# Deferring the gate transpose and the output-bias product of the routing into the next pair's first steps, with dedicated gate buffers and a moved recurrence

A Trainium2 kernel in raw Bass, reviewed for correctness before it was run.

## The reference

~~~python
import numpy as np
import jax
import jax.numpy as jnp
def _softmax(x, axis=-1):
    return jax.nn.softmax(x, axis=axis)
def _gelu(x):
    return jax.nn.gelu(x, approximate=True)
def _silu(x):
    return jax.nn.silu(x)
def _sigmoid(x):
    return jax.nn.sigmoid(x)
def _layernorm(x, axis=-1, eps=1e-05):
    m = jnp.mean(x, axis=axis, keepdims=True)
    v = jnp.var(x, axis=axis, keepdims=True)
    return (x - m) / jnp.sqrt(v + eps)
def _scatter_add(tgt, idx, src, axis=0):
    return tgt.at[idx].add(src)
def _segment_sum(src, seg, n):
    return jax.ops.segment_sum(src, seg, n)
kernel_name = 'mk_decoder_postln_d1_seqx_r4_3c8a14'
def setup_inputs(seed: int=0):
    np.random.seed(seed)
    _w = jnp.asarray
    def _rec_inputs():
        import jax
        import jax.numpy as jnp
        _rk = jax.random.key(seed)
        x = -0.0003929 + 0.9999 * jax.random.normal(jax.random.fold_in(_rk, 1), (16, 128, 256), jnp.float32)
        _lenS = 128 - jax.random.randint(jax.random.fold_in(_rk, 7), (16,), 0, max(1, 128 // 4) + 1, jnp.int32)
        _lenS2 = 128 - jax.random.randint(jax.random.fold_in(_rk, 8), (16,), 0, max(1, 128 // 4) + 1, jnp.int32)
        _ctx_1024P = jax.random.normal(jax.random.fold_in(_rk, 11), (16, 16, 256), jnp.float32)
        _ctx_1024c = jax.random.dirichlet(jax.random.fold_in(_rk, 511), 0.3 * jnp.ones((16,), jnp.float32), (16, 128))
        _ctx_1024t = jnp.einsum('bsk,bkd->bsd', _ctx_1024c, _ctx_1024P)
        _ctx_1024t = _ctx_1024t * jax.lax.rsqrt(jnp.mean(jnp.square(_ctx_1024t)) + 1e-12) * 0.953939
        ctx_1024 = 2.81802e-05 + 1.00001 * (_ctx_1024t + 0.3 * jax.random.normal(jax.random.fold_in(_rk, 611), (16, 128, 256), jnp.float32))
        return (x, ctx_1024)
    x, ctx_1024 = _rec_inputs()
    def _L0_attn_setup():
        import jax, jax.numpy as jnp
        import numpy as np
        EMBED = 256
        N_HEAD = 16
        HEAD_DIM = EMBED // N_HEAD
        key = jax.random.key(seed)
        ks = jax.random.split(key, 9)
        def xavier(k, shape, fan_in, fan_out):
            bound = float(np.sqrt(6.0 / (fan_in + fan_out)))
            return jax.random.uniform(k, shape, jnp.float32, -bound, bound)
        x = jax.random.normal(ks[0], (4, 512, EMBED), jnp.float32)
        wq = xavier(ks[1], (N_HEAD, EMBED, HEAD_DIM), EMBED, HEAD_DIM)
        wk = xavier(ks[2], (N_HEAD, EMBED, HEAD_DIM), EMBED, HEAD_DIM)
        wv = xavier(ks[3], (N_HEAD, EMBED, HEAD_DIM), EMBED, HEAD_DIM)
        bq = jnp.zeros((N_HEAD, 1, HEAD_DIM), jnp.float32)
        bk = jnp.zeros((N_HEAD, 1, HEAD_DIM), jnp.float32)
        bv = jnp.zeros((N_HEAD, 1, HEAD_DIM), jnp.float32)
        bnd = 1.0 / float(np.sqrt(EMBED))
        wo = jax.random.uniform(ks[4], (EMBED, EMBED), jnp.float32, -bnd, bnd)
        bo = jax.random.uniform(ks[5], (EMBED,), jnp.float32, -bnd, bnd)
        return {'x': x, 'wq': wq, 'bq': bq, 'wk': wk, 'bk': bk, 'wv': wv, 'bv': bv, 'wo': wo, 'bo': bo}
    _L0_attn_all = _L0_attn_setup()
    _L0_attn_in = {k: v for k, v in _L0_attn_all.items() if k in ('wq', 'bq', 'wk', 'bk', 'wv', 'bv', 'wo', 'bo')}
    del _L0_attn_all
    def _L0_xattn_setup():
        import jax, jax.numpy as jnp
        import numpy as np
        B, T, D = (8, 512, 256)
        key = jax.random.key(seed)
        k1, k2, k3, k4 = jax.random.split(key, 4)
        k = jax.random.normal(k1, (B, T, D), dtype=jnp.float32)
        v = jax.random.normal(k2, (B, T, D), dtype=jnp.float32)
        w = jax.random.uniform(k3, (D,), dtype=jnp.float32, minval=0.0005, maxval=0.008)
        u = 0.1 * jax.random.normal(k4, (D,), dtype=jnp.float32)
        return {'k': k, 'v': v, 'w': w, 'u': u}
    _L0_xattn_all = _L0_xattn_setup()
    _L0_xattn_in = {k: v for k, v in _L0_xattn_all.items() if k in ('w', 'u')}
    del _L0_xattn_all
    def _L0_ffn_setup():
        import jax, jax.numpy as jnp
        import numpy as np
        B, S, H, E, K, F = (4, 512, 256, 8, 128, 1024)
        key = jax.random.key(seed)
        k0, k1, k2, k3 = jax.random.split(key, 4)
        sc = lambda d: 1.0 / np.sqrt(d).astype(np.float32)
        return {'x': jax.random.normal(k0, (B, S, H), jnp.float32), 'Wg': jax.random.normal(k1, (E, H), jnp.float32) * sc(H), 'W1': jax.random.normal(k2, (E, H, F), jnp.float32) * sc(H), 'b1': jnp.zeros((E, F), jnp.float32), 'W2': jax.random.normal(k3, (E, F, H), jnp.float32) * sc(F), 'b2': jnp.zeros((E, H), jnp.float32)}
    _L0_ffn_all = _L0_ffn_setup()
    _L0_ffn_in = {k: v for k, v in _L0_ffn_all.items() if k in ('Wg', 'W1', 'b1', 'W2', 'b2')}
    del _L0_ffn_all
    return {'x': x, 'ctx_1024': ctx_1024, 'L0_attn_wq': _L0_attn_in['wq'], 'L0_attn_bq': _L0_attn_in['bq'], 'L0_attn_wk': _L0_attn_in['wk'], 'L0_attn_bk': _L0_attn_in['bk'], 'L0_attn_wv': _L0_attn_in['wv'], 'L0_attn_bv': _L0_attn_in['bv'], 'L0_attn_wo': _L0_attn_in['wo'], 'L0_attn_bo': _L0_attn_in['bo'], 'L0_xattn_w': _L0_xattn_in['w'], 'L0_xattn_u': _L0_xattn_in['u'], 'L0_ffn_Wg': _L0_ffn_in['Wg'], 'L0_ffn_W1': _L0_ffn_in['W1'], 'L0_ffn_b1': _L0_ffn_in['b1'], 'L0_ffn_W2': _L0_ffn_in['W2'], 'L0_ffn_b2': _L0_ffn_in['b2']}
def reference(x, ctx_1024, L0_attn_wq, L0_attn_bq, L0_attn_wk, L0_attn_bk, L0_attn_wv, L0_attn_bv, L0_attn_wo, L0_attn_bo, L0_xattn_w, L0_xattn_u, L0_ffn_Wg, L0_ffn_W1, L0_ffn_b1, L0_ffn_W2, L0_ffn_b2):
    import jax
    import jax.numpy as jnp
    def _L0_attn_ref(x, wq, bq, wk, bk, wv, bv, wo, bo):
        import jax, jax.numpy as jnp
        import numpy as np
        EMBED = 256
        N_HEAD = 16
        HEAD_DIM = EMBED // N_HEAD
        q = jnp.einsum('bsd,hde->bhse', x, wq) + bq
        k = jnp.einsum('bsd,hde->bhse', x, wk) + bk
        v = jnp.einsum('bsd,hde->bhse', x, wv) + bv
        scale = 1.0 / jnp.sqrt(jnp.asarray(q.shape[-1], q.dtype))
        scores = jax.nn.softmax(jnp.einsum('bhse,bhte->bhst', q, k) * scale, axis=-1)
        att = jnp.einsum('bhst,bhte->bhse', scores, v)
        b, h, s, e = att.shape
        att = att.transpose(0, 2, 1, 3).reshape(b, s, h * e)
        return att @ wo.T + bo
    def _L0_xattn_ref(k, v, w, u):
        import jax, jax.numpy as jnp
        import numpy as np
        B, T, D = (8, 512, 256)
        Tn = k.shape[-2]
        kt = jnp.moveaxis(k, -2, 0)
        vt = jnp.moveaxis(v, -2, 0)
        ed = jnp.exp(-w)
        eg = jnp.exp(w)
        def step(carry, xs):
            A, Bm = carry
            kk, vv, t = xs
            out = A + jnp.exp(u + kk) * (vv * Bm + jnp.maximum(t - 1.0, 0.0))
            inc = jnp.where(t == 0.0, 0.0, 1.0)
            A = ed * A + inc * jnp.exp(kk) * vv
            Bm = eg * Bm + inc * jnp.exp(-kk)
            return ((A, Bm), out)
        A0 = jnp.zeros_like(kt[0])
        B0 = jnp.zeros_like(kt[0])
        ts = jnp.arange(Tn, dtype=k.dtype)
        (_, _), out = jax.lax.scan(step, (A0, B0), (kt, vt, ts))
        return jnp.moveaxis(out, 0, -2)
    def _L0_ffn_ref(x, Wg, W1, b1, W2, b2):
        import jax, jax.numpy as jnp
        import numpy as np
        B, S, H, E, K, F = (4, 512, 256, 8, 128, 1024)
        b, s, h = x.shape
        logits = jnp.einsum('bsh,eh->bse', x, Wg)
        Sm = jnp.swapaxes(jax.nn.softmax(logits, axis=-1), 1, 2)
        G, I = jax.lax.top_k(Sm, K)
        ex = jnp.take_along_axis(x[:, None, :, :], I[..., None], axis=2)
        h1 = jax.nn.gelu(jnp.einsum('bekh,ehf->bekf', ex, W1) + b1[None, :, None, :])
        out = jnp.einsum('bekf,efh->bekh', h1, W2) + b2[None, :, None, :]
        out = G[..., None] * out
        new_x = jnp.zeros_like(x).at[jnp.arange(b)[:, None, None], I].add(out)
        return new_x
    x = _layernorm(x + _L0_attn_ref(x, L0_attn_wq, L0_attn_bq, L0_attn_wk, L0_attn_bk, L0_attn_wv, L0_attn_bv, L0_attn_wo, L0_attn_bo), axis=-1)
    x = _layernorm(x + _L0_xattn_ref(x, ctx_1024, L0_xattn_w, L0_xattn_u), axis=-1)
    x = _layernorm(x + _L0_ffn_ref(x, L0_ffn_Wg, L0_ffn_W1, L0_ffn_b1, L0_ffn_W2, L0_ffn_b2), axis=-1)
    return x
_drawn_inputs = setup_inputs
def setup_inputs(seed=0):
    import zlib
    import numpy as np
    out = dict(_drawn_inputs(seed))
    spreads = {'L0_attn_bq': (0.0, 0.368),
     'L0_attn_bk': (0.0, 0.8),
     'L0_attn_bv': (0.0, 0.276),
     'L0_ffn_b1': (0.0, 0.1),
     'L0_ffn_b2': (0.0, 0.1)}
    factors = {'L0_attn_bo': 2.894}
    for name, (base, spread) in spreads.items():
        noise = np.random.default_rng([zlib.crc32(name.encode()), seed]).standard_normal(out[name].shape)
        drawn = base * np.exp(spread * noise) if base else spread * noise
        out[name] = jnp.asarray(drawn.astype(out[name].dtype))
    for name, factor in factors.items():
        out[name] = (out[name] * factor).astype(out[name].dtype)
    return out
~~~

## The kernel before

This version passed the check below.

Parts that the change does not touch are left out, as marked.

~~~python
from contextlib import ExitStack
import concourse.bass as bass
from concourse import mybir
F32 = mybir.dt.float32
F32R = mybir.dt.float32r
F16 = mybir.dt.float16
BF16 = mybir.dt.bfloat16
ALU = mybir.AluOpType
ACT = mybir.ActivationFunctionType
AX_X = mybir.AxisListType.X
P = 128
EPS = 1e-5
def decoder_layer(nc, x, ctx_in, wq, wk, wv, wo, cols, bv, bo, wg, w1, b1, w2, b2, out):
    B, S, D = x.shape
    E, _, F = w1.shape
    H = 16
    DH = D // H
    C = D // P
    HC = H // C
    HQ = HC // 2
    FC = F // P
    G = FC // 2
    PAIR = 2
    NPAIR = B // PAIR
    TOK = PAIR * S
    BOTH = 2 * TOK
    VW = DH + 1
    QUADS = PAIR * C * 2
    UNITS = PAIR * C
    SLOTS = 2 * G
    RING = 4
    PW = C * F // G
    assert S == P and C == 2 and DH == 16 and BOTH == 512 and NPAIR * PAIR == B
    assert SLOTS * E > ROUTE_STEP[-1] and E % 2 == 0
    with ExitStack() as ctx:
        def sb(name, shape, dt=F32):
            return ctx.enter_context(nc.sbuf_tensor(name, shape, dt))
        def sem(name):
            return ctx.enter_context(nc.semaphore(name))
# ... lines 40 to 85 left out
        spare = sb("spare", [P, 5])
        var_eps = sb("var_eps", [P, 3, PAIR])
        rstd = sb("rstd", [P, 3, PAIR])
        y1t = sb("y1t", [P, C, PAIR, S])
        ctx_t = sb("ctx_t", [P, C, PAIR, S])
        exp_k = sb("exp_k", [P, C, PAIR, S])
        exp_uk = sb("exp_uk", [P, C, PAIR, S])
        inc_a = sb("inc_a", [P, C, PAIR, S])
        inc_b = sb("inc_b", [P, C, PAIR, S])
        x2 = sb("x2", [P, PAIR, D])
        next_hi = sb("next_hi", [P, C, TOK], F32R)
        next_lo = sb("next_lo", [P, C, TOK], F32R)
        x2t_hi = sb("x2t_hi", [P, C, TOK], F32R)
        x2t_lo = sb("x2t_lo", [P, C, TOK], F32R)
        logits = sb("logits", [P, PAIR, E])
        route_exps = sb("route_exps", [P, PAIR, E])
        route_max = sb("route_max", [P, PAIR])
        route_sum = sb("route_sum", [P, PAIR])
        route_inv = sb("route_inv", [P, PAIR])
        next_gate = sb("next_gate", [P, PAIR, E])
        gate = sb("gate", [P, PAIR, E])
        w1_raw = sb("w1_raw", [P, 2, C * F])
        w2_raw = sb("w2_raw", [P, 2, C * F])
        w1_hi = sb("w1_hi", [P, C * F], F32R)
        w1_lo = sb("w1_lo", [P, C * F], F32R)
        w2_hi = sb("w2_hi", [P, C * F], F32R)
        w2_lo = sb("w2_lo", [P, C * F], F32R)
        h_all = sb("h_all", [P, RING, BOTH])
        h_hi = sb("h_hi", [P, G, BOTH], F32R)
        h_lo = sb("h_lo", [P, G, BOTH], F32R)
        acc = sb("acc", [P, PAIR, D])
        projections = w2_raw[:, 1].rearrange("p (i c d) -> p i c d", i=4, c=C)
        w1h = w1_hi[:].rearrange("p (c f) -> p c f", c=C)
        w1l = w1_lo[:].rearrange("p (c f) -> p c f", c=C)
        w2h = w2_hi[:].rearrange("p (c d) -> p c d", c=FC)
        w2l = w2_lo[:].rearrange("p (c d) -> p c d", c=FC)
        gt_hi = xt_hi[:].rearrange("p c n -> p (c n)")[0:E, 0:TOK]
        gt_lo = xt_lo[:].rearrange("p c n -> p (c n)")[0:E, 0:TOK]
        logits_t = exp_uk[:].rearrange("p c j t -> p (c j t)")[:, 0:TOK]
        scan_a, scan_b = inc_a, inc_b
        mix = exp_k[:]
        up_ps = [ctx.enter_context(nc.psum_tensor(f"up_ps{i}", [P, BOTH], F32)) for i in range(2)]
        down_ps = [ctx.enter_context(nc.psum_tensor(f"down_ps{i}", [P, 512], F32)) for i in range(2)]
        bank = [ctx.enter_context(nc.psum_tensor(f"bank{i}", [P, 512], F32)) for i in range(4)]
        def group(w, g):
            return w.rearrange("p (c f) -> p c f", c=C)[:, :, g * F // G:(g + 1) * F // G]
        def by_chunk(t):
            return t[:].rearrange("p (c n) -> p c n", c=C)
        def by_head(t):
            return t[:].rearrange("p (h t) -> p h t", h=HQ)
        def by_tile(t):
            return t[:].rearrange("p (j d) -> p j d", j=PAIR)
        def by_cjt(t):
# ... lines 139 to 227 left out
        CONSTS = 8
# ... lines 229 to 291 left out
        def _(pe):
            def product(ps, hi, lo, rhs_hi, rhs_lo, first=True, last=True):
                nc.tensor.matmul(ps, hi, rhs_hi, start=first, stop=False)
                nc.tensor.matmul(ps, hi, rhs_lo, start=False, stop=False)
# ... lines 296 to 326 left out
            def turn_probs(p, u):
                if u == 0 and not first(p):
                    pe.wait_ge(x2_ready, p)
                for i in range(2):
                    g = 2 * u + i
                    pe.wait_ge(probs_ready, QUADS * p + (g + 1))
                    for h in range(HQ):
                        mm = nc.tensor.transpose(by_head(bank[2 + i])[:, h, :], probs[:, u % 2, i, h, :], ident[:])
                    mm.then_inc(pt_ps, 1)
            def weigh_values(p, u):
                c, j = divmod(u, PAIR)
# ... lines 338 to 341 left out
                for i in range(2):
                    pe.wait_ge(pt_ready, QUADS * p + (2 * u + i + 1))
                    for h in range(HQ):
# ... lines 345 to 351 left out
                        nc.tensor.matmul(ps, lo, v_hi[:, j, head, :], start=False, stop=False)
                        mm = nc.tensor.matmul(ps, lo, v_mid[:, j, head, :], start=False, stop=True)
                    mm.then_inc(pv_ps, 1)
            def attend(p, s):
                if s == X_STEP:
                    pe.wait_ge(x_loaded, 16 * (p + 1))
                    turn(by_chunk(bank[0]), x_in).then_inc(xt_ps, 1)
                if s == QK_STEP:
                    if first(p):
                        pe.wait_ge(proj_ready, 2)
                    else:
                        pe.wait_ge(ctx_t_ready, p)
                    pe.wait_ge(xt_ready, p + 1)
                    project(by_chunk(bank[1])[:, 0, :], 0, 0)
                    project(by_chunk(bank[1])[:, 1, :], 0, 1).then_inc(q_ps, 1)
                    project(by_chunk(bank[2])[:, 0, :], 1, 0)
                    project(by_chunk(bank[2])[:, 1, :], 1, 1).then_inc(k_ps, 1)
                if s == V_STEP:
                    if first(p):
                        pe.wait_ge(proj_ready, 4)
                    else:
                        pe.wait_ge(y1_sum, p)
                    project_rows(by_tile(bank[3])[:, 0, :], 2, 0)
                    project_rows(by_tile(bank[3])[:, 1, :], 2, 1).then_inc(v_ps, 1)
                if s == SCORE_STEP[0]:
                    pe.wait_ge(q_ready, p + 1)
                    if not first(p):
                        pe.wait_ge(exps_ready, p)
                for u in range(UNITS):
                    if s == SCORE_STEP[u]:
                        scores(p, u)
                    if s == TURN_STEP[u]:
                        turn_probs(p, u)
                    if s == VALUE_STEP[u]:
                        weigh_values(p, u)
                if s == ATT_STEP:
                    pe.wait_ge(att_ready, UNITS * (p + 1))
                    turn(by_chunk(bank[2]), att).then_inc(att_t_ps, 1)
                if s == WO_STEP:
                    pe.wait_ge(att_t_ready, p + 1)
                    project_rows(by_tile(bank[3])[:, 0, :], 3, 0)
                    project_rows(by_tile(bank[3])[:, 1, :], 3, 1).then_inc(wo_ps, 1)
                if s == CTX_STEP:
                    pe.wait_ge(ctx_loaded, 16 * (p + 1))
                    turn(by_chunk(bank[1]), ctx_sb).then_inc(ctx_t_ps, 1)
                if s == Y1_STEP:
                    pe.wait_ge(y1_ready, p + 1)
                    turn(by_chunk(bank[0]), y1).then_inc(y1t_ps, 1)
                if s == BACK_STEP:
                    pe.wait_ge(mix_ready, p + 1)
                    for j in range(PAIR):
                        for c in range(C):
                            mm = nc.tensor.transpose(by_tile(bank[2])[:, j, c * P:(c + 1) * P], mix[:, c, j, :], ident[:])
                    mm.then_inc(x2_ps, 1)
            def route(b, part):
                if part == 0:
                    pe.wait_ge(x2_ready, b + 1)
                    for c in range(C):
                        for t in range(PAIR):
                            mm = nc.tensor.transpose(bank[c][:, t * S:(t + 1) * S], x2[:, t, c * P:(c + 1) * P], ident[:])
                        mm.then_inc(x2t_ps, 1)
                if part == 1:
                    if first(b):
                        pe.wait_ge(dve_setup, DVE_SETUP)
                    pe.wait_ge(x2t_ready, C * (b + 1))
                    for kc in range(C):
                        mm = product(bank[2][:, 0:TOK], wg_hi[:, kc, :], wg_lo[:, kc, :],
                                     next_hi[:, kc, :], next_lo[:, kc, :], kc == 0, kc == C - 1)
                    mm.then_inc(logits_t_ps, 1)
                if part == 2:
                    pe.wait_ge(logits_t_ready, b + 1)
                    for t in range(PAIR):
                        mm = nc.tensor.transpose(bank[3][:, t * P:(t + 1) * P], logits_t[:, t * S:(t + 1) * S], ident[:])
                    mm.then_inc(logits_ps, 1)
                if part == 4:
                    pe.wait_ge(gate_ready, b + 1)
                    for t in range(PAIR):
                        mm = nc.tensor.transpose(bank[2][0:E, t * S:(t + 1) * S], next_gate[:, t, :], ident[:])
                    mm.then_inc(gate_t_ps, 1)
                if part == 5:
                    pe.wait_ge(gate_t_ready, b + 1)
                    for t in range(PAIR):
                        rows = slice(t * S, (t + 1) * S)
                        mm = product(by_tile(bank[0])[:, t, :], gt_hi[:, rows], gt_lo[:, rows], b2_hi[:], b2_lo[:])
                    mm.then_inc(b2_ps, 1)
            def up(n, g):
                pe.wait_ge(w1_ready, G * n + (g + 1))
                if g >= 2:
                    pe.wait_ge(gelu_done, G * n + (g - 1))
                for k in range(2):
                    cols = slice((2 * g + k) * P, (2 * g + k + 1) * P)
                    for kc in range(C):
                        mm = product(up_ps[g % 2][:, k * TOK:(k + 1) * TOK], w1h[:, kc, cols], w1l[:, kc, cols],
                                     x2t_hi[:, kc, :], x2t_lo[:, kc, :], kc == 0, kc == C - 1)
                mm.then_inc(up_done, 1)
            def down(n, g):
                pe.wait_ge(w2_ready, G * n + (g + 1))
                pe.wait_ge(h_ready, G * n + (g + 1))
                for k in range(2):
                    c = 2 * g + k
                    for t in range(PAIR):
                        cols = slice(k * TOK + t * S, k * TOK + (t + 1) * S)
                        mm = product(down_ps[t][:, 0:D], h_hi[:, g, cols], h_lo[:, g, cols],
                                     w2h[:, c, :], w2l[:, c, :], c == 0, c == FC - 1)
                        if c == FC - 1:
                            mm.then_inc(down_done, 1)
            def expert(n, g):
                if g < G:
                    up(n, g)
                else:
                    down(n, g - G)
            pe.wait_ge(masks_made, MASKS)
            for s in ALL_STEPS:
                attend(0, s)
                if s in ROUTE_STEP:
                    route(0, ROUTE_STEP.index(s))
            with pe.Fori(0, NPAIR - 1) as b:
                pe.wait_ge(x2t_moved, b * 2 + 2)
                for e in range(E):
                    for g in range(SLOTS):
                        s = e * SLOTS + g
                        expert(b * E + e, g)
                        if s == X_STEP:
                            pe.wait_ge(x2_biased, b + 1)
                        attend(b + 1, s)
                        if s in ROUTE_STEP:
                            route(b + 1, ROUTE_STEP.index(s))
            pe.wait_ge(x2t_moved, 2 * NPAIR)
            with pe.Fori(0, E) as e:
                for g in range(SLOTS):
                    expert(e + (NPAIR - 1) * E, g)
        @block.scalar
        def _(act):
            def attend(p, s):
                if s == X_STEP:
                    act.wait_ge(xt_ps, p + 1)
                    nc.scalar.activation(xt_hi[:], by_chunk(bank[0]), ACT.Copy).then_inc(xt_hi_ready, 1)
                if s == QK_STEP:
                    act.wait_ge(q_ps, p + 1)
                    for dst in (q_all, q_hi):
                        for c in range(C):
                            a = nc.scalar.activation(dst[:, c, :], by_chunk(bank[1])[:, c, :], ACT.Identity,
                                                     bias=bq_scaled[:, c:c + 1], scale=DH ** -0.5)
                    a.then_inc(q_hi_ready, 1)
                    act.wait_ge(k_ps, p + 1)
                    for dst in (k_both[:, 0], k_hi):
                        for c in range(C):
# ... lines 499 to 501 left out
                for u in range(UNITS):
                    if s == EXP_STEP[u]:
                        for i in range(2):
                            act.wait_ge(shifted, QUADS * p + (2 * u + i + 1))
                            nc.scalar.activation(probs[:, u % 2, i], probs[:, u % 2, i], ACT.Exp).then_inc(probs_ready, 1)
                    if s == TURN_STEP[u]:
                        for i in range(2):
                            g = 2 * u + i
                            act.wait_ge(pt_ps, QUADS * p + (g + 1))
                            if u > 0:
                                act.wait_ge(pv_ps, QUADS * p + (g - 1))
                            nc.scalar.activation(pt_hi[:, i], by_head(bank[2 + i]), ACT.Copy).then_inc(pt_hi_ready, 1)
                if s == ATT_STEP:
                    act.wait_ge(att_t_ps, p + 1)
                    nc.scalar.activation(xt_hi[:], by_chunk(bank[2]), ACT.Copy).then_inc(att_hi_ready, 1)
                if s == CTX_STEP:
                    act.wait_ge(ctx_t_ps, p + 1)
                    nc.scalar.activation(ctx_t[:], by_cjt(bank[1]), ACT.Copy).then_inc(ctx_t_ready, 1)
                if s == XEXP_STEP:
                    act.wait_ge(y1t_ps, p + 1)
                    k = by_cjt(bank[0])
                    nc.scalar.activation(exp_k[:], k, ACT.Exp)
# ... lines 524 to 527 left out
                    a.then_inc(exps_ready, 1)
            def route(b, part):
                if part == 0:
                    for c in range(C):
                        act.wait_ge(x2t_ps, C * b + (c + 1))
                        nc.scalar.activation(next_hi[:, c, :], bank[c][:, 0:TOK], ACT.Copy).then_inc(x2t_hi_ready, 1)
                if part == 1:
                    act.wait_ge(logits_t_ps, b + 1)
                    nc.scalar.activation(logits_t, bank[2][:, 0:TOK], ACT.Copy).then_inc(logits_t_ready, 1)
                if part == 3:
                    act.wait_ge(route_step, 4 * b + 2)
                    nc.scalar.activation(route_exps[:], logits[:], ACT.Exp).then_inc(route_exp, 1)
                if part == 4:
                    act.wait_ge(gate_t_ps, b + 1)
                    nc.scalar.activation(gt_hi, bank[2][0:E, 0:TOK], ACT.Copy).then_inc(gate_hi_ready, 1)
            def hidden_hi(n, g):
                act.wait_ge(gelu_done, G * n + (g + 1))
                nc.scalar.activation(h_hi[:, g, :], h_all[:, g, :], ACT.Copy).then_inc(h_hi_ready, 1)
            def hidden(n, e, g):
                act.wait_ge(up_done, G * n + (g + 1))
                for k in range(2):
                    bias = (b1_all[:, e * FC + 2 * g + k:e * FC + 2 * g + k + 1] if isinstance(e, int)
# ... lines 550 to 559 left out
            def split_projection(i):
                nc.scalar.activation(proj_hi[:, i], projections[:, i], ACT.Copy).then_inc(proj_hi_ready, 1)
            act.wait_ge(proj_loaded, 16 * 4)
            split_projection(0)
            split_projection(1)
            attend(0, X_STEP)
            split_projection(2)
            split_projection(3)
            act.wait_ge(consts_loaded, 16 * CONSTS)
            nc.scalar.activation(bq_scaled[:], bqk[:, 0, :], ACT.Copy, scale=DH ** -0.5).then_inc(act_setup, 1)
            nc.scalar.activation(b2_hi[:], b2_raw[:], ACT.Copy).then_inc(act_setup, 1)
            act.wait_ge(dve_setup, 1)
            nc.scalar.activation(wg_hi[:, :, 0:E], wg_raw[:], ACT.Copy).then_inc(act_setup, 1)
            act.wait_ge(act_setup, 3)
            for s in ALL_STEPS[X_STEP + 1:]:
                attend(0, s)
                if s == V_STEP:
                    nc.scalar.activation(decay[:, 0, :], wu[:, 0, :], ACT.Exp, scale=-1.0)
                    nc.scalar.activation(decay[:, 1, :], wu[:, 0, :], ACT.Exp).then_inc(decay_ready, 1)
                if s in ROUTE_STEP:
                    route(0, ROUTE_STEP.index(s))
                if s == MOVE_STEP:
                    move()
            with act.Fori(0, NPAIR - 1) as b:
                for e in range(E):
                    for g in range(SLOTS):
                        s = e * SLOTS + g
                        if g < G:
                            hidden(b * E + e, e, g)
                        attend(b + 1, s)
                        if s in ROUTE_STEP:
                            route(b + 1, ROUTE_STEP.index(s))
                        if s == MOVE_STEP:
                            move()
            nc.scalar.activation(spare[:, 4:5], spare[:, 3:4], ACT.Gelu_apprx_tanh)
            with act.Fori(0, E) as e:
                for g in range(G):
                    hidden(e + (NPAIR - 1) * E, e, g)
        @block.vector
        def _(dve):
            def low(dst, src, hi):
                return nc.vector.tensor_tensor(dst, src, hi.bitcast(F32), ALU.subtract)
            def moments_of(src, which, step, base):
                tiles = len(src)
                for j in range(tiles):
                    i = nc.vector.bn_stats(stats[:, j, :], src[j])
                i.then_inc(step, 1)
                dve.wait_ge(step, 2 * base + 1)
                nc.vector.tensor_copy(spare[:, which:which + 1], stats[:, 0, 1:2])
                for j in range(tiles):
                    i = nc.vector.bn_aggr(moments[:, which, j, :], stats[:, j, :])
# ... lines 611 to 629 left out
            def attend(p, s):
                if s == X_STEP:
                    dve.wait_ge(xt_hi_ready, p + 1)
                    low(xt_lo[:], by_chunk(bank[0]), xt_hi[:]).then_inc(xt_ready, 1)
                if s == QK_STEP + 1:
                    dve.wait_ge(q_hi_ready, p + 1)
# ... lines 636 to 656 left out
                for u in range(UNITS):
                    c, j = divmod(u, PAIR)
                    if s == SCORE_STEP[u]:
# ... lines 660 to 664 left out
                        for i in range(2):
# ... lines 666 to 669 left out
                            nc.vector.tensor_tensor(probs[:, u % 2, i], by_head(bank[i]),
                                                    neg_max[:, g, :].rearrange("p (h a) -> p h a", a=1).to_broadcast([P, HQ, S]),
                                                    ALU.add).then_inc(shifted, 1)
                    if s == TURN_STEP[u]:
                        for i in range(2):
# ... lines 675 to 678 left out
                    if s == VALUE_STEP[u]:
                        dve.wait_ge(pv_ps, QUADS * p + (2 * u + 2))
                        rows = bank[u % 2][:, 0:HC * VW].rearrange("p (h e) -> p h e", h=HC)
                        nc.vector.reciprocal(inv_sum[:, u, :], rows[:, :, DH]).then_inc(inv_ready, 1)
                        dve.wait_ge(inv_ready, UNITS * p + (u + 1))
                        nc.vector.tensor_tensor(att[:, j, c * P:(c + 1) * P].rearrange("p (h e) -> p h e", h=HC), rows[:, :, 0:DH],
                                                inv_sum[:, u, :].rearrange("p (h a) -> p h a", a=1).to_broadcast([P, HC, DH]),
                                                ALU.mult).then_inc(att_ready, 1)
                if s == ATT_STEP:
                    dve.wait_ge(att_hi_ready, p + 1)
                    low(xt_lo[:], by_chunk(bank[2]), xt_hi[:]).then_inc(att_t_ready, 1)
                if s == WO_STEP:
                    dve.wait_ge(wo_ps, p + 1)
                    dve.wait_ge(x_bo_ready, p + 1)
                    nc.vector.tensor_tensor(y1[:], by_tile(bank[3]), x_bo[:], ALU.add).then_inc(y1_sum, 1)
                    dve.wait_ge(y1_sum, p + 1)
                    moments_of([y1[:, j] for j in range(PAIR)], 0, ln1_step, p)
                if s == NORM1_STEP:
# ... lines 697 to 710 left out
                if s == REC_STEP[1]:
# ... lines 712 to 715 left out
                    nc.vector.tensor_tensor(flat, flat, ramp[:].rearrange("p (a t) -> p a t", a=1).to_broadcast([P, C * PAIR, S]),
                                            ALU.add).then_inc(xa_step, 1)
                if s == REC_STEP[2]:
                    dve.wait_ge(xa_step, 6 * p + 5)
                    nc.vector.tensor_tensor(mix, mix, exp_uk[:], ALU.mult).then_inc(xa_step, 1)
                    dve.wait_ge(xa_step, 6 * p + 6)
                    dve.wait_ge(mix_a_ready, p + 1)
                    nc.vector.tensor_tensor(mix, mix, y1t[:], ALU.add).then_inc(mix_ready, 1)
                if s == BACK_STEP:
                    dve.wait_ge(x2_ps, p + 1)
                    moments_of([by_tile(bank[2])[:, j] for j in range(PAIR)], 1, ln2_step, p)
                if s == NORM2_STEP:
                    norm([by_tile(bank[2])[:, j] for j in range(PAIR)], [x2[:, j] for j in range(PAIR)], 1, ln2_rstd, p).then_inc(x2_ready, 1)
            def over_experts(v):
                return v[:].rearrange("p (t a) -> p t a", a=1).to_broadcast([P, PAIR, E])
            def route(b, part):
                if part == 0:
                    for c in range(C):
                        dve.wait_ge(x2t_hi_ready, C * b + (c + 1))
                        low(next_lo[:, c, :], bank[c][:, 0:TOK], next_hi[:, c, :]).then_inc(x2t_ready, 1)
                if part == 2:
                    dve.wait_ge(logits_ps, b + 1)
                    lg = bank[3][:, 0:PAIR * P].rearrange("p (t e) -> p t e", t=PAIR)[:, :, 0:E]
                    nc.vector.tensor_reduce(route_max[:], lg, AX_X, ALU.max, negate=True).then_inc(route_step, 1)
                    dve.wait_ge(route_step, 4 * b + 1)
                    nc.vector.tensor_tensor(logits[:], lg, over_experts(route_max), ALU.add).then_inc(route_step, 1)
                if part == 3:
                    dve.wait_ge(route_exp, b + 1)
                    nc.vector.tensor_reduce(route_sum[:], route_exps[:], AX_X, ALU.add).then_inc(route_step, 1)
                    dve.wait_ge(route_step, 4 * b + 3)
                    nc.vector.reciprocal(route_inv[:], route_sum[:]).then_inc(route_step, 1)
                    dve.wait_ge(route_step, 4 * b + 4)
                    nc.vector.tensor_tensor(next_gate[:], route_exps[:], over_experts(route_inv), ALU.mult).then_inc(gate_ready, 1)
                if part == 4:
                    dve.wait_ge(gate_hi_ready, b + 1)
                    low(gt_lo, bank[2][0:E, 0:TOK], gt_hi).then_inc(gate_t_ready, 1)
                if part == 5:
                    dve.wait_ge(b2_ps, b + 1)
                    nc.vector.tensor_tensor(x2[:], by_tile(bank[0]), x2[:], ALU.add).then_inc(x2_biased, 1)
            def take_gates(b):
                dve.wait_ge(gate_ready, b + 1)
                nc.vector.tensor_copy(gate[:], next_gate[:]).then_inc(gates_taken, 1)
            def hidden_lo(n, g):
                dve.wait_ge(h_hi_ready, G * n + (g + 1))
                low(h_lo[:, g, :], h_all[:, g, :], h_hi[:, g, :]).then_inc(h_ready, 1)
            def add_expert(n, e, first=False):
                for t in range(PAIR):
                    dve.wait_ge(down_done, PAIR * n + (t + 1))
                    weight = gate[:, t, e:e + 1] if isinstance(e, int) else gate[:, t, bass.ds(e, 1)]
                    nc.vector.scalar_tensor_tensor(out=acc[:, t, :], in0=down_ps[t][:, 0:D], scalar=weight,
                                                   in1=x2[:, t, :] if first else acc[:, t, :],
                                                   op0=ALU.mult, op1=ALU.add).then_inc(added, 1)
            def split_w2(n, parity, half):
                dve.wait_ge(w2_loaded[parity], 16 * (half + 1))
# ... lines 770 to 772 left out
            def split_w1(n, parity, half, groups):
                if 0 in groups:
                    dve.wait_ge(w1_loaded[parity], 16 * (half + 1))
                for g in groups:
                    nc.vector.tensor_copy(group(w1_hi[:], g), group(w1_raw[:, parity], g)).then_inc(w1_hi_ready, 1)
            def expert(n, e, g, parity, half, start=False, last=False):
                if 0 < g < G:
                    hidden_lo(n, g - 1)
                if g == G - 1:
                    hidden_lo(n, g)
                if g in W1_GROUPS and not last:
                    split_w1(n + 1, 1 - parity, half + parity, W1_GROUPS[g])
                if g == SLOTS - 1:
                    add_expert(n, e, start)
                    if not last:
# ... lines 788 to 809 left out
            dve.wait_ge(dve_setup, 2)
            nc.vector.tensor_tensor_scan(ramp[:], ones[:], ones[:], 0.0, ALU.mult, ALU.add).then_inc(dve_setup, 1)
            dve.wait_ge(dve_setup, 3)
            nc.vector.tensor_scalar(ramp[:], ramp[:], -2.0, 0.0, ALU.add, ALU.max)
            split_projection(0)
            split_projection(1)
            attend(0, X_STEP)
            split_projection(2)
            split_projection(3)
            dve.wait_ge(masks_made, MASKS)
            for s in ALL_STEPS[X_STEP + 1:]:
                attend(0, s)
                if s == WO_STEP:
                    split_w1(0, 0, 0, range(G))
                if s == REC_STEP[-1]:
                    split_w2(0, 0, 0)
                if s == V_STEP:
                    dve.wait_ge(act_setup, 3)
                    low(wg_lo[:, :, 0:E], wg_raw[:], wg_hi[:, :, 0:E])
                    low(b2_lo[:], b2_raw[:], b2_hi[:]).then_inc(dve_setup, 1)
                if s == ATT_STEP:
                    dve.wait_ge(decay_ready, 1)
                    for i in range(2):
                        for c in range(C):
                            a = nc.vector.tensor_scalar(decay_row[:, i, c, :], ones[:], decay[:, i, c:c + 1], None, ALU.mult)
                    a.then_inc(dve_setup, 1)
                    dve.wait_ge(dve_setup, DVE_SETUP)
                if s in ROUTE_STEP:
                    route(0, ROUTE_STEP.index(s))
                if s == MOVE_STEP:
                    move()
            take_gates(0)
            with dve.Fori(0, NPAIR - 1) as b:
                dve.wait_ge(x2_biased, b + 1)
                dve.wait_ge(gates_taken, b + 1)
                for e in range(E):
                    for g in range(SLOTS):
                        s = e * SLOTS + g
                        attend(b + 1, s)
                        if s == SLOTS - 1:
                            dve.wait_ge(acc_free, b + 1)
                        expert(b * E + e, e, g, e % 2, b * (E // 2) + e // 2, start=e == 0)
                        if s == E * SLOTS - 1:
                            finish(b, 0)
                        if s in ROUTE_STEP:
                            route(b + 1, ROUTE_STEP.index(s))
                        if s == MOVE_STEP:
                            move()
                finish(b, 1)
                take_gates(b + 1)
            first_n = (NPAIR - 1) * E
            dve.wait_ge(x2_biased, NPAIR)
            dve.wait_ge(gates_taken, NPAIR)
            dve.wait_ge(acc_free, NPAIR)
            for g in range(SLOTS):
                expert(first_n, 0, g, 0, first_n // 2, start=True)
            with dve.Fori(0, E // 2 - 1) as k:
                for j in range(1, 3):
                    for g in range(SLOTS):
                        expert(k * 2 + (first_n + j), k * 2 + j, g, j % 2, k + (first_n + j) // 2)
            for g in range(SLOTS):
                expert(NPAIR * E - 1, E - 1, g, 1, NPAIR * E // 2 - 1, last=True)
            finish(NPAIR - 1, 0)
            finish(NPAIR - 1, 1)
        @block.gpsimd
        def _(pool):
            def root(which, tiles, step, eps_done, rstd_done, base):
                pool.wait_ge(step, 2 * base + 2)
                nc.gpsimd.tensor_tensor(var_eps[:, which, 0:tiles], moments[:, which, 0:tiles, 1], eps_row[:, 0:tiles],
                                        ALU.add).then_inc(eps_done, 1)
                pool.wait_ge(eps_done, base + 1)
                nc.gpsimd.tensor_tensor(rstd[:, which, 0:tiles], var_eps[:, which, 0:tiles], power[:, 0:tiles],
                                        ALU.pow).then_inc(rstd_done, 1)
            def attend(p, s):
                if s == X_STEP:
                    pool.wait_ge(x_loaded, 16 * (p + 1))
                    if not first(p):
                        pool.wait_ge(y1_sum, p)
                    for j in range(PAIR):
                        i = nc.gpsimd.tensor_tensor(x_bo[:, j], x_in[:, j], bo_all[:], ALU.add)
                    i.then_inc(x_bo_ready, 1)
                if s == WO_STEP:
                    root(0, PAIR, ln1_step, ln1_eps, ln1_rstd, p)
                if s == MIX_A_STEP:
                    pool.wait_ge(xa_step, 6 * p + 2)
                    pool.wait_ge(exps_ready, p + 1)
                    nc.gpsimd.tensor_tensor(y1t[:], y1t[:], scan_a[:], ALU.add).then_inc(mix_a_ready, 1)
                if s == BACK_STEP:
                    root(1, PAIR, ln2_step, ln2_eps, ln2_rstd, p)
# ... lines 899 to 903 left out
            def split_w1(n, g, parity):
                pool.wait_ge(w1_hi_ready, G * n + (g + 1))
                nc.gpsimd.tensor_tensor(group(w1_lo[:], g), group(w1_raw[:, parity], g), group(w1_hi[:], g).bitcast(F32),
                                        ALU.subtract).then_inc(w1_ready, 1)
            def expert(n, g, parity, last=False):
                if g < G - 1:
                    split_w2(n, g + 1, parity)
# ... lines 911 to 928 left out
            pool.wait_ge(consts_loaded, 16 * CONSTS)
            attend(0, X_STEP)
            for s in ALL_STEPS[X_STEP + 1:]:
                attend(0, s)
                if s == WO_STEP:
                    for g in range(G):
                        split_w1(0, g, 0)
            split_w2(0, 0, 0)
            with pool.Fori(0, NPAIR - 1) as b:
                for e in range(E):
                    for g in range(SLOTS):
                        attend(b + 1, e * SLOTS + g)
                        expert(b * E + e, g, e % 2)
                finish(b)
            first_n = (NPAIR - 1) * E
            for g in range(SLOTS):
                expert(first_n, g, 0)
            with pool.Fori(0, E // 2 - 1) as k:
                for j in range(1, 3):
                    for g in range(SLOTS):
                        expert(k * 2 + (first_n + j), g, j % 2)
            for g in range(SLOTS):
                expert(NPAIR * E - 1, g, 1, last=True)
            finish(NPAIR - 1)
X_STEP, QK_STEP, V_STEP, VSPLIT_STEP = 1, 3, 5, 13
SCORE_STEP = [8, 10, 24, 26]
EXP_STEP = [12, 13, 28, 29]
TURN_STEP = [14, 17, 30, 32]
VALUE_STEP = [16, 19, 31, 34]
ATT_STEP, CTX_STEP, WO_STEP, NORM1_STEP, Y1_STEP = 36, 37, 38, 40, 42
XEXP_STEP, MIX_A_STEP, BACK_STEP, NORM2_STEP = 44, 46, 53, 55
DIAGONAL_STEP = [[4, 5, 5, 6], [19, 20, 21, 22]]
REC_STEP = [45, 48, 49]
ROUTE_STEP = [57, 58, 59, 60, 62, 63]
W1_GROUPS = {2: [0], 3: [1], 4: [2, 3]}
MOVE_STEP = 61
ALL_STEPS = range(64)
MASKS = 6
DVE_SETUP = 5
def kernel(**inputs):
    import numpy as _np
    import concourse.bacc as _bacc
    from concourse.bass_utils import run_bass_kernel_spmd as _run
    a = {k.replace("L0_", ""): _np.asarray(v) for k, v in inputs.items()}
    D = a["x"].shape[2]
    E, F = a["ffn_b1"].shape
    by_in = lambda w: w.transpose(1, 0, 2).reshape(D, D)
    laid = {
        "x": a["x"], "ctx": a["ctx_1024"],
# ... lines 978 to 987 left out
    for name, v in laid.items():
        arrays[f"in_{name}_dram"] = _np.ascontiguousarray(v)
        args.append(nc.dram_tensor(f"in_{name}_dram", v.shape, mybir.dt.from_np(v.dtype), kind="ExternalInput").ap())
    out = nc.dram_tensor("out_dram", a["x"].shape, F32, kind="ExternalOutput").ap()
# ... lines 992 to 994 left out
~~~

## The change

The last two parts of the routing chain (the transposed gates and the gate-weighted `b2` product) move from the end of one pair's 64 steps to steps 0 and 1 of the trip that runs that pair's experts. They then overlap with expert 0's first matmuls instead of lengthening the tail. The split gates get their own SBUF tensors instead of borrowing `xt_hi` and `xt_lo`, and the bias product moves from `bank[0]` to `bank[3]`, so the next pair's input transpose no longer waits for it. The remaining routing steps and the recurrence steps are spread again over the schedule.

~~~diff
--- before.py
+++ after.py
@@ -97,8 +97,10 @@
         next_lo = sb("next_lo", [P, C, TOK], F32R)
         x2t_hi = sb("x2t_hi", [P, C, TOK], F32R)
         x2t_lo = sb("x2t_lo", [P, C, TOK], F32R)
         logits = sb("logits", [P, PAIR, E])
+        gate_t_hi = sb("gate_t_hi", [E, TOK], F32R)
+        gate_t_lo = sb("gate_t_lo", [E, TOK], F32R)
         route_exps = sb("route_exps", [P, PAIR, E])
         route_max = sb("route_max", [P, PAIR])
         route_sum = sb("route_sum", [P, PAIR])
         route_inv = sb("route_inv", [P, PAIR])
@@ -114,14 +116,13 @@
         h_hi = sb("h_hi", [P, G, BOTH], F32R)
         h_lo = sb("h_lo", [P, G, BOTH], F32R)
         acc = sb("acc", [P, PAIR, D])
         projections = w2_raw[:, 1].rearrange("p (i c d) -> p i c d", i=4, c=C)
+        gt_hi, gt_lo = gate_t_hi[:], gate_t_lo[:]
         w1h = w1_hi[:].rearrange("p (c f) -> p c f", c=C)
         w1l = w1_lo[:].rearrange("p (c f) -> p c f", c=C)
         w2h = w2_hi[:].rearrange("p (c d) -> p c d", c=FC)
         w2l = w2_lo[:].rearrange("p (c d) -> p c d", c=FC)
-        gt_hi = xt_hi[:].rearrange("p c n -> p (c n)")[0:E, 0:TOK]
-        gt_lo = xt_lo[:].rearrange("p c n -> p (c n)")[0:E, 0:TOK]
         logits_t = exp_uk[:].rearrange("p c j t -> p (c j t)")[:, 0:TOK]
         scan_a, scan_b = inc_a, inc_b
         mix = exp_k[:]
         up_ps = [ctx.enter_context(nc.psum_tensor(f"up_ps{i}", [P, BOTH], F32)) for i in range(2)]
@@ -369,9 +370,9 @@
                 if s == V_STEP:
                     if first(p):
                         pe.wait_ge(proj_ready, 4)
                     else:
-                        pe.wait_ge(y1_sum, p)
+                        pe.wait_ge(x2_biased, p)
                     project_rows(by_tile(bank[3])[:, 0, :], 2, 0)
                     project_rows(by_tile(bank[3])[:, 1, :], 2, 1).then_inc(v_ps, 1)
                 if s == SCORE_STEP[0]:
                     pe.wait_ge(q_ready, p + 1)
@@ -431,9 +432,9 @@
                 if part == 5:
                     pe.wait_ge(gate_t_ready, b + 1)
                     for t in range(PAIR):
                         rows = slice(t * S, (t + 1) * S)
-                        mm = product(by_tile(bank[0])[:, t, :], gt_hi[:, rows], gt_lo[:, rows], b2_hi[:], b2_lo[:])
+                        mm = product(by_tile(bank[3])[:, t, :], gt_hi[:, rows], gt_lo[:, rows], b2_hi[:], b2_lo[:])
                     mm.then_inc(b2_ps, 1)
             def up(n, g):
                 pe.wait_ge(w1_ready, G * n + (g + 1))
                 if g >= 2:
@@ -470,15 +471,19 @@
                 for e in range(E):
                     for g in range(SLOTS):
                         s = e * SLOTS + g
                         expert(b * E + e, g)
-                        if s == X_STEP:
-                            pe.wait_ge(x2_biased, b + 1)
+                        if s in GATE_STEP:
+                            route(b, 4 + GATE_STEP.index(s))
                         attend(b + 1, s)
                         if s in ROUTE_STEP:
                             route(b + 1, ROUTE_STEP.index(s))
             pe.wait_ge(x2t_moved, 2 * NPAIR)
-            with pe.Fori(0, E) as e:
+            for g in range(SLOTS):
+                expert((NPAIR - 1) * E, g)
+                if g in GATE_STEP:
+                    route(NPAIR - 1, 4 + GATE_STEP.index(g))
+            with pe.Fori(1, E) as e:
                 for g in range(SLOTS):
                     expert(e + (NPAIR - 1) * E, g)
         @block.scalar
         def _(act):
@@ -585,15 +590,21 @@
                     for g in range(SLOTS):
                         s = e * SLOTS + g
                         if g < G:
                             hidden(b * E + e, e, g)
+                        if s in GATE_STEP:
+                            route(b, 4 + GATE_STEP.index(s))
                         attend(b + 1, s)
                         if s in ROUTE_STEP:
                             route(b + 1, ROUTE_STEP.index(s))
                         if s == MOVE_STEP:
                             move()
             nc.scalar.activation(spare[:, 4:5], spare[:, 3:4], ACT.Gelu_apprx_tanh)
-            with act.Fori(0, E) as e:
+            for g in range(G):
+                hidden((NPAIR - 1) * E, 0, g)
+                if g in GATE_STEP:
+                    route(NPAIR - 1, 4 + GATE_STEP.index(g))
+            with act.Fori(1, E) as e:
                 for g in range(G):
                     hidden(e + (NPAIR - 1) * E, e, g)
         @block.vector
         def _(dve):
@@ -750,9 +761,9 @@
                     dve.wait_ge(gate_hi_ready, b + 1)
                     low(gt_lo, bank[2][0:E, 0:TOK], gt_hi).then_inc(gate_t_ready, 1)
                 if part == 5:
                     dve.wait_ge(b2_ps, b + 1)
-                    nc.vector.tensor_tensor(x2[:], by_tile(bank[0]), x2[:], ALU.add).then_inc(x2_biased, 1)
+                    nc.vector.tensor_tensor(x2[:], by_tile(bank[3]), x2[:], ALU.add).then_inc(x2_biased, 1)
             def take_gates(b):
                 dve.wait_ge(gate_ready, b + 1)
                 nc.vector.tensor_copy(gate[:], next_gate[:]).then_inc(gates_taken, 1)
             def hidden_lo(n, g):
@@ -839,15 +850,17 @@
                 if s == MOVE_STEP:
                     move()
             take_gates(0)
             with dve.Fori(0, NPAIR - 1) as b:
-                dve.wait_ge(x2_biased, b + 1)
-                dve.wait_ge(gates_taken, b + 1)
                 for e in range(E):
                     for g in range(SLOTS):
                         s = e * SLOTS + g
+                        if s in GATE_STEP:
+                            route(b, 4 + GATE_STEP.index(s))
                         attend(b + 1, s)
                         if s == SLOTS - 1:
+                            dve.wait_ge(x2_biased, b + 1)
+                            dve.wait_ge(gates_taken, b + 1)
                             dve.wait_ge(acc_free, b + 1)
                         expert(b * E + e, e, g, e % 2, b * (E // 2) + e // 2, start=e == 0)
                         if s == E * SLOTS - 1:
                             finish(b, 0)
@@ -857,12 +870,15 @@
                             move()
                 finish(b, 1)
                 take_gates(b + 1)
             first_n = (NPAIR - 1) * E
-            dve.wait_ge(x2_biased, NPAIR)
-            dve.wait_ge(gates_taken, NPAIR)
-            dve.wait_ge(acc_free, NPAIR)
             for g in range(SLOTS):
+                if g in GATE_STEP:
+                    route(NPAIR - 1, 4 + GATE_STEP.index(g))
+                if g == SLOTS - 1:
+                    dve.wait_ge(x2_biased, NPAIR)
+                    dve.wait_ge(gates_taken, NPAIR)
+                    dve.wait_ge(acc_free, NPAIR)
                 expert(first_n, 0, g, 0, first_n // 2, start=True)
             with dve.Fori(0, E // 2 - 1) as k:
                 for j in range(1, 3):
                     for g in range(SLOTS):
@@ -955,12 +971,13 @@
 EXP_STEP = [12, 13, 28, 29]
 TURN_STEP = [14, 17, 30, 32]
 VALUE_STEP = [16, 19, 31, 34]
 ATT_STEP, CTX_STEP, WO_STEP, NORM1_STEP, Y1_STEP = 36, 37, 38, 40, 42
-XEXP_STEP, MIX_A_STEP, BACK_STEP, NORM2_STEP = 44, 46, 53, 55
+XEXP_STEP, MIX_A_STEP, BACK_STEP, NORM2_STEP = 44, 48, 53, 55
 DIAGONAL_STEP = [[4, 5, 5, 6], [19, 20, 21, 22]]
-REC_STEP = [45, 48, 49]
-ROUTE_STEP = [57, 58, 59, 60, 62, 63]
+REC_STEP = [48, 49, 50]
+ROUTE_STEP = [57, 59, 60, 61]
+GATE_STEP = [0, 1]
 W1_GROUPS = {2: [0], 3: [1], 4: [2, 3]}
 MOVE_STEP = 61
 ALL_STEPS = range(64)
 MASKS = 6
~~~

## The check

The check is the build for the chip, then a run in the instruction-level simulator with its race detector on. The run must end, and the outputs must be finite and agree with the reference within bounds. The ways it can end:

A. it passes
B. a data race: two accesses to the same memory (SBUF, PSUM or DRAM) that nothing orders, a PSUM bank conflict among them
C. a semaphore race: a wait that different increments can meet, or an increment or clear that is not ordered with a wait and can change what the wait sees
D. deadlock or hang: instructions wait on each other for ever, whether the build finds the cycle, the simulator stops, or the run times out
E. NaN or inf turns up in an output or on the way
F. wrong values: finite, but they differ from the reference by more than the check allows
G. a read of memory that was never written or still holds another tile's data, or an access out of bounds
H. the build refuses the kernel: no space, an operand or instruction that the hardware rules do not allow, or a check of the builder such as low-precision accumulation
I. the chip stops the program with an error

## The review, before the run

The removed waits carry the most risk, so each shared resource is traced first.

**`bank[0]`.** The X_STEP transpose lost `pe.wait_ge(x2_biased, b + 1)`. The bank's last earlier use is now `route` part 0. ACT and DVE both read it there, and PE waits for `x2t_ready, C * (b + 1)` in part 1. Safe.

**`bank[3]`.**
- Part 2's logits are read by DVE. ACT's exp waits `route_step, 4 * b + 2`, DVE waits `route_exp`, and `gate_ready` follows; PE waits for that in part 4 at step 0.
- Part 5 at step 1 writes the bank and DVE reads it, raising `x2_biased`.
- The next writer is the V projection at step 5, which now has `pe.wait_ge(x2_biased, p)` with p = b + 1. That is the right count.
- The dropped `y1_sum` wait is covered, because PE has already waited for `y1_ready` and `x2_ready`.

**`bank[2]`.** The gate transposes at step 0 follow the `logits_t_ready` wait. Their readers end at `gate_t_ready`, which part 5 awaits at step 1, before QK writes the bank at step 3.

**`gate_t_hi`, `gate_t_lo`.** ACT writes hi, DVE writes lo after `gate_hi_ready`, and PE reads both after `gate_t_ready`. The next ACT write waits for `gate_t_ps`, which PE raises after the earlier product. The shape [8, 256] matches `bank[2][0:E, 0:TOK]`, and every element is written.

**`xt_hi`, `xt_lo`.** With the alias gone, the X_STEP writes only need PE's earlier WO reads to be finished. `xt_ps` comes later in PE order, so they are.

**`x2`.** Part 5 updates it on DVE at step 1. PE's part 0 reads precede `b2_ps`. The first `add_expert` is at step 7, and the self-waits `x2_biased, b + 1` and `gates_taken, b + 1` now stand just before it. Nothing on DVE reads `x2` or `gate` between steps 1 and 7. Norm 2 rewrites `x2` only at step 55.

**`next_gate`.** PE reads it at step 0. DVE's next write is at step 61, after it waited `gate_hi_ready`, which follows `gate_t_ps`.

**Counts.** Parts 4 and 5 run for b = 0..6 in the loop and once for `NPAIR - 1` in the tail, eight times on PE, ACT and DVE alike. `x2_biased` therefore reaches 8, as the tail's wait needs. `take_gates` also runs 1 + 7 times. Peeling expert 0 and using `Fori(1, E)` on PE and ACT keeps n = 56..63.

**Deadlock.**
- At step 0, PE does `up` then part 4, ACT does `hidden` then part 4, and DVE waits `gate_hi_ready`. For part 4, PE needs only `gate_ready` from the previous trip.
- At step 1, PE needs step 0's `gate_t_ready` and DVE needs `b2_ps`. There is no cycle.
- Pool's MIX_A at step 48 waits `xa_step, 6 * p + 2` from DVE's recurrence, starting at step 48. That DVE work needs `exps_ready` from step 44 and nothing from Pool at step 48 or later. DVE waits `mix_a_ready` at step 50.
- `mix_ready` at step 50 precedes BACK_STEP 53.

**Move.** At step 61, routing part 3 still precedes `move()` on both engines. The last `up` of the pair is at step 59, and ACT's `hidden` and DVE's `hidden_lo` at that step order the overwrite of `x2t_hi` and `x2t_lo`. `logits_t` overwrites `exp_uk` at step 59, after its last read at step 50.

**PSUM bits.** Two successive start groups in one bank, each finished before the next, are the pattern used before in `bank[0]` and in the V projection of `bank[3]`. The arithmetic is unchanged.

**Least trusted place: SBUF space.** The two new tensors cost 1 KiB each on every partition. The visible tensors take about 112 KiB: 64 KiB of weights, 24 KiB of hidden activations and about 24 KiB of 2 KiB tiles. An estimate of the omitted declarations brings the total near 200 KiB, against about 208 KiB usable on the Trainium skill's SBUF page. The older aliases suggest space was tight, but 2 KiB probably fits. The recurrence's omitted lines are the second unknown; their waits are by count, not by step.

Chances: A 82%, B 5%, C 1%, D 3%, E 1%, F 1%, G 1%, H 6%, I 0%.

Forecast: A

## The result

The version passed the check.

## Which parts matter

Each of these was run through the same check:

- the change without its part at lines 122 to 373 (from `gt_hi = xt_hi[:].rearrange("p c n -> p (c n)")[0:E, 0:TOK]`) of the kernel before: passed the check
- the change without its part at lines 754 to 844 (from `nc.vector.tensor_tensor(x2[:], by_tile(bank[0]), x2[:], ALU.add).then_`) of the kernel before: deadlocked ("DeadlockException: Deadlock detected! / simulate(): machine quiescent with 19 timeline(s) still parked — deadlock: /   core 0 I-2330: parked on SemWait { wait: SyncWait { sync_type: semaphore, id: 110, ant_name: Some("xt_ps"), wait_mode: sem_ge_reg, wait_value: None, wait_reg: Some("Activation_tmp_2327") }, receive_overhead_ns: 8 }")

## Why

The change moves `route` parts 4 and 5 from the end of one trip to steps 0 and 1 of the next. Every wait that assumed their results at the top of a trip therefore had to move too.

**The place of DVE's `x2_biased` wait decides whether it ends.** `x2_biased` has one producer, DVE's own add in part 5. `ROUTE_STEP` now has four entries, so the prologue runs only parts 0 to 3, and `x2_biased` is 0 when DVE enters its `Fori`. The change puts `dve.wait_ge(x2_biased, b + 1)` at step 7, after DVE's part 5 at step 1, just before `add_expert` first reads `x2`.

The run without the part at lines 754 to 844 shows the slip. It keeps the two waits at the top of the loop, so in the first trip DVE waits for a 1 that only its own later code can add. The chain in code order is:
- DVE stops at the loop top and never reaches part 4 or 5.
- PE passes part 4 at step 0. At step 1 it waits in part 5 for `gate_t_ready`, which DVE raises in part 4.
- ACT passes its own part 4. At X_STEP it waits for `xt_ps` to reach 2, which PE would raise just after part 5.

The printed line names the ACT wait on `xt_ps`. That wait is the end of the chain, not its cause. The same run also leaves DVE's part 5 on `bank[0]` while PE writes `bank[3]`. What that mismatch alone would do is not run, because the hang comes first.

**The tail loop has the same shape.** `route(NPAIR - 1, ...)` comes at g = 0 and 1, and the three waits come at `g == SLOTS - 1`. Parts 4 and 5 run seven times in the loop and once here, so `x2_biased` reaches `NPAIR` = 8. Leaving the tail's waits in front of its loop would make DVE wait for itself again; not run.

**`bank[3]` is ordered twice.** DVE reads it in part 5 at step 1, and PE's V projection writes it at step 5. The new `pe.wait_ge(x2_biased, p)` orders the two. The run without the part at lines 122 to 373 goes back to `y1_sum` and still passes. In that run PE waits for `xt_ready, p + 1` at QK_STEP. DVE raises `xt_ready` in X_STEP, after part 5 in its own order, so the read is already behind.

**The aliased gate buffers are ordered too.** The same run restores the `xt_hi` and `xt_lo` aliases, because the later assignment of `gt_hi` wins. It passes because PE runs part 5 before the X_STEP transpose in step 1. ACT overwrites `xt_hi` only after `xt_ps`, and DVE overwrites `xt_lo` only after `xt_hi_ready`. The dedicated tensors remove the sharing and the new V wait states its order directly, but neither is needed to pass.

**`bank[0]` and `x2`.** The X_STEP transpose lost its wait, which is sound because part 5 no longer uses `bank[0]`. Its earlier readers are covered by `x2t_ready` in part 1. `x2` is read by PE in part 0 and rewritten by DVE in part 5 after `b2_ps`.

**Not settled.** No run isolates the moved recurrence steps, the peeled expert on PE and ACT, or the removed X_STEP wait. Their safety rests on reading and on the whole version passing.

## On a chip

No chip run is shown, and nothing shown tells whether the overlap saves time. DVE's part 5 write to `x2` is followed by its own read in `add_expert`. The Trainium skill's page "VectorE: DVE Perf Modes" reports stale same-engine reads measured between two consecutive instructions with no semaphore, gone with one instruction between them, and says AWS's compiler treats a same-engine read after a write as needing a semaphore. Here other DVE instructions stand between the two, and the code keeps the `x2_biased` wait as well.

## The review in hindsight

The forecast was right. The deciding steps were the count that takes `x2_biased` to 8 and the remark that the DVE self-waits "now stand just before" the first `add_expert`. The second run, with both waits also at the loop top, hangs; by the code it is the one on `x2_biased` that cannot be met there.

The review did not say why the old place was impossible. It calls the waits self-waits, but its deadlock part, which follows PE, ACT, DVE and Pool, does not spell out that DVE is the only producer of `x2_biased`, nor that the prologue no longer runs part 5. With those two facts the hang of the second run could have been foreseen.

It credited the V wait and the removed alias as what makes those places safe. The first run shows that neither is needed to pass; by the code the other covers are `xt_ready` at QK_STEP, and PE's order of part 5 before the X_STEP transpose. Naming SBUF space as the least trusted place was reasonable with declarations left out, and the build accepted it.

## What to carry to other kernels

When a stage moves from the end of one loop trip into the next, check where each wait on its result now stands against the new producer and the first use, and check the first trip and the peeled tail separately. A wait for a count that only the waiting engine raises must come after the instruction that brings the semaphore to that count in that engine's code. In a deadlock report, follow the parked wait back to its producer: the wait printed may be several steps from the cause. A passing run without a wait or a separate buffer suggests that something else orders the same pair; find it in the code before relying on either.
